# A change to a kernel

A Trainium2 kernel in raw Bass. Each change is traced through the code before it is run; then its result is given, and at the end why.

## The inputs

From the reference program:

~~~python
kernel_name = 'mk_pixart_resid_d1_seqx_r8_bc4d80'
~~~

The reference program's inputs, by name, type and shape:

~~~text
x: float32 [16, 128, 128]
ctx_1024: float32 [16, 128, 128]
cond_1024: float32 [16, 128]
L0_xcond_fusion_W: float32 [128, 256]
L0_xcond_fusion_b: float32 [128]
L0_xcond_ln_gamma: float32 [128]
L0_xcond_ln_beta: float32 [128]
L0_ffn_Wq: float32 [128, 128]
L0_ffn_bq: float32 [128]
L0_ffn_Wk: float32 [128, 128]
L0_ffn_bk: float32 [128]
L0_ffn_Wv: float32 [128, 128]
L0_ffn_bv: float32 [128]
L0_ffn_Wo: float32 [128, 128]
L0_ffn_bo: float32 [128]
L0_ffn_router_w: float32 [128, 1]
L0_ffn_router_b: float32 [1]
L0_ffn_W1: float32 [4, 128, 512]
L0_ffn_b1: float32 [4, 512]
L0_ffn_W2: float32 [4, 512, 128]
L0_ffn_b2: float32 [4, 128]
L0_ffn_ln1_g: float32 [128]
L0_ffn_ln1_b: float32 [128]
L0_ffn_ln2_g: float32 [128]
L0_ffn_ln2_b: float32 [128]
~~~

## The kernel

This version passes the check below. Parts that the changes do not touch are left out, as marked.

~~~python
from contextlib import ExitStack
import concourse.bass as bass
from concourse import mybir
F32 = mybir.dt.float32
BF16 = mybir.dt.bfloat16
F32R = mybir.dt.float32r
I32 = mybir.dt.int32
U32 = mybir.dt.uint32
ALU = mybir.AluOpType
ACT = mybir.ActivationFunctionType
AX = mybir.AxisListType
P = 128
CHUNK = 512
TPC = CHUNK // P
LAYERS = 4
NHEAD = 16
HD = P // NHEAD
NE = 4
DFF = 512
# ... lines 20 to 23 left out
RSQRT_STEPS = ((0.7038757896311395, 1.6818510386049268), (0.50000015752812, 1.5000004725843))
VW = 32
R_COND, R_GAMMA, R_BETA, R_FB, R_BQ, R_BK, R_G1, R_B1LN, R_BV, R_B1 = 0, 4, 5, 6, 7, 8, 9, 10, 11, 12
NVEC = R_B1 + NE * FC
STEPS = 8
HALVES = 2
ROW = 2 * P + 4
PHASES = ((1, 5), (2, 4), (3, 10))
PAIRS = STEPS // 2
def build(nc, x, ctx_w, cond, fusion_w, fusion_b, ln_gamma, ln_beta, wq, bq, wk, bk, wv, bv, wo, bo,
          router_w, router_b, w1, b1, w2, b2, ln1_g, ln1_b, ln2_g, ln2_b, out):
    B, S, D = x.shape
# ... lines 36 to 38 left out
    SCALE = float(HD) ** -0.5
    with ExitStack() as stack:
        def sb(name, shape, dt=F32):
            return stack.enter_context(nc.sbuf_tensor(name, shape, dt))
        def sem(name):
            return stack.enter_context(nc.semaphore(name))
        scores = stack.enter_context(nc.psum_tensor("scores", [P, 4, 512], F32))
        bank = [scores[:, i, :] for i in range(4)]
        bank += [stack.enter_context(nc.psum_tensor(f"bank{i}", [P, 512], F32)) for i in range(4, 8)]
        x_rows = sb("x_rows", [P, NT, P])
        ident = sb("ident", [P, P])
        rw_s = sb("rw_s", [P, 1])
# ... lines 51 to 57 stand in the diff
        fwT = sb("fwT", [P, 2, P])
        vec_rows = sb("vec_rows", [NVEC, P])
        vec = sb("vec", [P, NVEC])
        wq_s, wk_s, wv_s, wo_s = (sb(n, [P, P]) for n in ("wq_s", "wk_s", "wv_s", "wo_s"))
        w1_s, w2_s = sb("w1_s", [P, NE * DFF]), sb("w2_s", [P, NE * DFF])
        rb_bc = sb("rb_bc", [P, 1])
# ... lines 64 to 67 left out
        with nc.sbuf_tensor("early", [P, 4, 4 * CHUNK], F32) as early:
            pass
        second_stacks = sb("second_stacks", [P, 2, NHEAD // 4, CHUNK], F32R)
        late = sb("late", [P, 2 * 4 * CHUNK])
# ... lines 72 to 83 left out
        neg_gamma, neg_beta = sb("neg_gamma", [P, 1]), sb("neg_beta", [P, 1])
        fus = sb("fus", [P, CHUNK])
        x1 = fus[:, :].rearrange("p (t c) -> p t c", c=P)
        xn = sb("xn", [P, TPC, P])
        xnb = sb("xnb", [P, 2, TPC, P])
        xnT = sb("xnT", [P, CHUNK])
# ... lines 90 to 95 stand in the diff
        def v_block(t, hh):
            at = (t * NHEAD + hh) * VW
            return v_z[:, at:at + VW]
        def v_dims(j):
            at = j * (VW + HD)
            return v_z[:, at:at + TPC * 4 * 4 * VW].rearrange("p (n y) -> p n y", y=4 * VW)[:, :, 0:HD]
        mneg = sb("mneg", [P, 2, 4, 32], BF16)
        mnegT = sb("mnegT", [P, 2, P], BF16)
        probs = sb("probs", [P, 2, NHEAD, P])
        max_banks, exp_banks = (scores[:, at:at + 2, :].rearrange("p i (j q) -> p i j q", q=P) for at in (0, 2))
        sums = sb("sums", [P, P])
        att = sb("att", [P, CHUNK])
# ... lines 108 to 117 left out
        def phase_of(i):
            return sum(at <= i for at in first_slot[1:])
# ... lines 120 to 122 left out
        k_spread, q_spread = (nc.dram_tensor(n, [NG - 1, NHEAD // 4, P, CHUNK], F32) for n in ("key_stacks", "query_stacks"))
# ... lines 124 to 130 left out
        before = sb("before", [P, NT + 1, NE])
# ... lines 132 to 149 left out
        hid = space[:, 0:1024].rearrange("p (i c) -> p i c", i=2)
        hidT = space[:, 1024:2048].rearrange("p (i c) -> p i c", i=2)
        space = h[1]
        xs = space[:, 0:512].rearrange("p (i c) -> p i c", i=4)
        acc = space[:, 512:1024].rearrange("p (i c) -> p i c", i=4)
        acc_st = space[:, 1024:1048].rearrange("p (i c) -> p i c", i=4)
# ... lines 156 to 168 stand in the diff
        tile_in = [sem(f"tile_in{i}") for i in range(NS)]
        scattered = [s[f"scattered{g}"] for g in range(NG)]
        def col(r):
            return vec[:, r:r + 1]
        def tiles(ap):
            return ap.rearrange("p (t c) -> p t c", c=P)
        def chunk_of(k):
            c = (k % STEPS) // 2
            return slice(c * CHUNK, (c + 1) * CHUNK)
# ... lines 178 to 186 left out
        def wait(eng, name, value):
            if not isinstance(value, int) or value > 0:
                eng.wait_ge(s[name], value)
        def token_stats(dve, ch, src, slot, first=0, between=None):
            for i in range(TPC):
                last = dve.bn_stats(st[:, slot, first + i, :], src(i))
# ... lines 193 to 196 left out
        class Coefficients:
# ... lines 198 to 214 left out
            def link(self, i):
# ... lines 216 to 235 left out
                if i < 11:
                    step, j = divmod(i - 5, 3)
                    half, one_and_half = RSQRT_STEPS[step]
# ... lines 239 to 247 left out
        def normalise(dve, dst, src, slot, first=0, between=None):
# ... lines 249 to 266 left out
        def _(sp):
            xr = x.rearrange("b s d -> s b d")
            r = 0
            for v in (cond[0:LAYERS, :], ln_gamma, ln_beta, fusion_b, bq, bk, ln1_g, ln1_b, bv,
                      b1.rearrange("e (c d) -> (e c) d", d=P)):
                v2 = v if len(v.shape) == 2 else v.rearrange("(o d) -> o d", o=1)
                if r == 0:
                    sp.dma_start(x_rows[:, 0:TPC, :], xr[:, 0:TPC, :]).then_inc(x_in[0], 16)
                    sp.dma_start(ctx_rows[:, :, :], ctx_w[0:LAYERS].rearrange("l h i -> h l i")).then_inc(s["ctx_in"], 16)
                sp.dma_start(vec_rows[r:r + v2.shape[0], :], v2).then_inc(s["vec_in"], 16)
                r += v2.shape[0]
            for c in range(1, NG):
                sp.dma_start(x_rows[:, TPC * c:TPC * (c + 1), :], xr[:, TPC * c:TPC * (c + 1), :]).then_inc(x_in[c], 16)
            sp.dma_start(fw_rows[:, :, :], fusion_w.rearrange("h (a i) -> h a i", a=2)).then_inc(s["fw_in"], 16)
            for t, w in ((wq_s, wq), (wk_s, wk), (wv_s, wv), (wo_s, wo)):
                sp.dma_start(t[:, :], w).then_inc(s["attw_in"], 16)
            for t, v in ((bo_bc, bo), (g2_bc, ln2_g), (b2ln_bc, ln2_b), (rb_bc, router_b)):
                sp.dma_start(t[:, :], v.rearrange("(o d) -> o d", o=1).to_broadcast([P, v.shape[0]])).then_inc(s["bc_in"], 16)
            sp.dma_start(rw_s[:, :], router_w).then_inc(s["rw_in"], 16)
            sp.dma_start(w1_s[:, :].rearrange("d (e f) -> d e f", e=NE), w1.rearrange("e d f -> d e f")).then_inc(s["w1_in"], 16)
            for e in range(NE):
                sp.dma_start(w2_s[:, e * DFF:(e + 1) * DFF].rearrange("f (c d) -> f c d", d=P),
                             w2[e].rearrange("(c f) d -> f c d", f=P)).then_inc(s["w2_in"], 16)
            sp.wait_ge(s["blank_r"], 1)
            sp.dma_start(table.ap().rearrange("(k p) c -> p k c", p=P),
                         blank[:, :].unsqueeze(1).to_broadcast([P, ROWS // P, ROW])).then_inc(s["blanked"], 16)
            sp.wait_ge(s["prep_T"], 1)
            sp.dma_start(b2_bc, b2.rearrange("(o e) d -> o (e d)", o=1).to_broadcast([P, NE * P])).then_inc(s["b12_in"], 16)
            sp.wait_ge(s["s_ready"], LAYERS * STEPS)
            sp.dma_start(b1_bc, b1.rearrange("(o e) f -> o (e f)", o=1).to_broadcast([P, NE * DFF])).then_inc(s["b12_in"], 16)
# ... lines 297 to 303 stand in the diff
                sp.dma_start(stacks[g % 2][:, :, :].bitcast(F32), dram.ap()[g - 1].rearrange("j p c -> p j c")).then_inc(s[into], 16)
            for g in range(1, NG):
                if g == 1:
                    sp.wait_ge(s["h_ready"], LAYERS * STEPS)
                else:
                    sp.wait_ge(s["st_p"], HALVES * TPC * (g - 1))
                spread_rows(g, k_spread, k_hi, k_lo, (0, 1), (2, 3), "k_hi_r", "k_lo_r", "k_out", "k_in", k_st)
                spread_rows(g, q_spread, q_hi, q_lo, (0, 2), (1, 3), "q_hi_r", "q_lo_r", "q_out", "q_in", q_st)
            for i in range(NS):
                b = phase_of(i)
                if i == first_slot[b]:
                    sp.wait_ge(s["steer_r"], b + 1)
                    for g in range(PHASES[b - 1][0] + 1 if b else 0, PHASES[b][0] + 1):
                        sp.wait_ge(scattered[g], 16 * TPC)
                row = sp.value_load(steer[0:1, 2, i:i + 1], min_val=0, max_val=ROWS - P)
                sp.dma_start(sorted_tile(i), table.ap()[bass.ds(row, P), :]).then_inc(tile_in[i], 16)
            sp.wait_ge(s["out_done"], 16 * NS)
        @block.gpsimd
        def _(pool):
            pool.memset(ident[:, :], 0.0).then_inc(s["ident_done"], 1)
            pool.memset(ident_bf[:, :], 0.0).then_inc(s["ident_done"], 1)
            pool.wait_ge(s["ident_done"], 2)
            for m in (ident[:, :], ident_bf[:, :]):
                pool.affine_select(out=m, in_=m, compare_op=ALU.not_equal, fill=1.0, base=0,
                                   pattern=[[-1, P]], channel_multiplier=1).then_inc(s["ident_done"], 1)
            pool.memset(blank[:, :], 1.0).then_inc(s["blank_r"], 1)
            pool.memset(minus_half[:, :], -0.5)
            pool.memset(a_buf[0][:, :, :, 0:1], 0.0).then_inc(s["pool_init"], 1)
            pool.memset(a_buf[1][:, :, :, P - 1:P], 0.0).then_inc(s["pool_init"], 1)
            pool.memset(mneg[:, :, :, :], 0.0).then_inc(s["pool_init"], 1)
            pool.memset(ones_z[:, :, :], 0.0).then_inc(s["pool_init"], 1)
# ... lines 335 to 343 left out
            def layer_norm(l, j):
# ... lines 345 to 352 left out
                pool.tensor_tensor(ln_sum[:, :, :], pair_st[:, slot, :, 1:3], pair_st[:, slot, :, 4:6],
                                   ALU.add).then_inc(s["ln_p"], 1)
                after(1)
                pool.tensor_tensor(var4, diff, diff, ALU.mult).then_inc(s["ln_p"], 1)
                after(2)
                pool.tensor_scalar(v, ln_sum[:, :, 1], 4.0 / P, 4.0 * EPS, ALU.mult, ALU.add).then_inc(s["ln_p"], 1)
                after(4)
                pool.tensor_tensor(v, v, var4, ALU.add).then_inc(s["ln_p"], 1)
# ... lines 361 to 366 left out
                pool.tensor_scalar(pair_co[:, slot, 0, :], r, -2.0, 1.0, ALU.mult, ALU.mult).then_inc(s["ln_p"], 1)
                pool.tensor_tensor(pair_co[:, slot, 1, :], ln_sum[:, :, 0], r, ALU.mult).then_inc(s["ln_p"], 1)
# ... lines 369 to 380 left out
            pool.wait_ge(s["pool_init"], 4)
            for j in range(4):
                pool.memset(ones_z[:, j, j * HD:(j + 1) * HD], 1.0).then_inc(s["pool_init"], 1)
# ... lines 384 to 402 left out
            def coefficients(n, slot):
                def after(i):
                    pool.wait_ge(s["norm_p"], LINKS * n + i)
                diff, v, var4, r = (norm_tmp[:, i, :] for i in range(4))
                pool.wait_ge(s["norm_st_r"], n + 1)
                pool.tensor_tensor(diff, norm_st[:, slot, :, 1], norm_st[:, slot, :, 4], ALU.subtract).then_inc(s["norm_p"], 1)
                pool.tensor_tensor(norm_sum[:, :, :], norm_st[:, slot, :, 1:3], norm_st[:, slot, :, 4:6],
                                   ALU.add).then_inc(s["norm_p"], 1)
                after(1)
                pool.tensor_tensor(var4, diff, diff, ALU.mult).then_inc(s["norm_p"], 1)
                after(2)
                pool.tensor_scalar(v, norm_sum[:, :, 1], 4.0 / P, 4.0 * EPS, ALU.mult, ALU.add).then_inc(s["norm_p"], 1)
                after(4)
                pool.tensor_tensor(v, v, var4, ALU.add).then_inc(s["norm_p"], 1)
                after(5)
                pool.tensor_tensor(r, v, minus_half[:, 0:TPC], ALU.pow).then_inc(s["norm_p"], 1)
                after(6)
                pool.tensor_scalar(norm_co[:, slot, 0, :], r, 2.0, 1.0, ALU.mult, ALU.mult).then_inc(s["norm_p"], 1)
                pool.tensor_tensor(norm_co[:, slot, 1, :], norm_sum[:, :, 0], r, ALU.mult).then_inc(s["norm_p"], 1)
                after(8)
                pool.sem_inc(s["norm_co_r"], 1)
            def residual(g):
                pool.wait_ge(s["xn_r"], g + 1)
                wait(pool, "r1_r", g - 1)
                pool.tensor_tensor(xnb[:, g % 2, :, :], xn[:, :, :], bo_bc[:, :].unsqueeze(1).to_broadcast([P, TPC, P]),
                                   ALU.add).then_inc(s["xnb_r"], 1)
            def skip_rows(g):
                pool.wait_ge(s["x1_r"], g + 1)
                pool.tensor_tensor(pay[:, TPC * g:TPC * g + TPC, P:2 * P], x1[:, :, :],
                                   b2ln_bc[:, :].unsqueeze(1).to_broadcast([P, TPC, P]), ALU.add).then_inc(s["x1b_r"], 1)
            def running_counts(g):
                pool.wait_ge(s["mask_r"], g + 1)
                for t in range(TPC * g, TPC * g + TPC):
                    wait(pool, "cum_r", t)
                    pool.tensor_tensor(before[:, t + 1, :], before[:, t, :], mask[:, t, :], ALU.add).then_inc(s["cum_r"], 1)
            def scatter_rows(g, first=0, last=TPC):
                pool.wait_ge(s["place_r"], g + 1)
                pool.wait_ge(s["xh1_r"], g + 1)
                pool.wait_ge(s["x1b_r"], g + 1)
# ... lines 442 to 467 left out
            def spread(p):
                pool.wait_ge(s["acc_r"], min(2 * p + 2, NS))
                wait(pool, "acc_rs_r", p)
                pool.tensor_scalar(acc_var[:, :], acc_mv[:, p % 4, :, 1], EPS, 1.0, ALU.add, ALU.mult).then_inc(s["acc_p"], 1)
# ... lines 472 to 474 left out
            def put(i):
                pool.wait_ge(s["o_r"], i + 1)
                rows = sorted_tile(i)
                pool.indirect_dma_start(out.rearrange("b s d -> (b s) d"),
                                        bass.IndirectOffsetOnAxis(rows[:, 2 * P:2 * P + 1].bitcast(U32), 0),
                                        rows[:, 0:P], None, bounds_check=NT * P - 1, oob_is_err=False).then_inc(s["out_done"], 16)
# ... lines 481 to 494 left out
        def _(pe):
            def turn(dst, src, n=P):
                return pe.transpose(dst, src, ident[0:n, 0:n])
            pe.wait_ge(s["ident_done"], 4)
# ... lines 499 to 501 left out
            last.then_inc(s["prep_T"], 1)
            pe.wait_ge(s["vec_in"], 16 * 10)
            turn(bank[1][:, 0:NVEC], vec_rows[:, :], NVEC).then_inc(s["prep_T"], 1)
            def turn_x(c):
                pe.wait_ge(s["x_norm"], c + 1)
                for t in range(TPC):
                    last = turn(rows_bank(c)[:, t * P:(t + 1) * P], n_buf[:, c, t, :])
                last.then_inc(s["x_rowsT"], 1)
            def gate_in(l, k, layer0=False):
                n = l * STEPS + k
                if layer0:
                    wait(pe, "b_r", n - 2)
                    pe.wait_ge(s["x_cols"], k // 2 + 1)
# ... lines 515 to 521 left out
            def to_rows(l, k):
                n, m = l * STEPS + k, l * PAIRS + k // 2
                if l == 0 and 0 <= k < 4:
                    pe.wait_ge(s["x_cols"], k + 1)
# ... lines 526 to 528 left out
                src = h[k % 2][:, chunk_of(k)]
                for t in range(TPC):
                    dst = rows_bank(k)[:, t * P:(t + 1) * P]
# ... lines 532 to 538 left out
            def to_cols(l, k):
                n = l * STEPS + k
                wait(pe, *norm_done(l, k))
                wait(pe, "h_ready", n)
                for t in range(TPC):
                    last = turn(cols_bank[:, t * P:(t + 1) * P], n_buf[:, k % 4, t, :])
                last.then_inc(s["cols_ready"], 1)
            turn_x(0)
            pe.wait_ge(s["prep_cols"], 2)
            def window(l, j, first=0, last=PAIRS, layer0=False):
# ... lines 549 to 551 left out
                if first <= j - 3 < last:
                    to_cols(l, 2 * j - 6)
# ... lines 554 to 557 left out
                if first <= j - 3 < last:
                    to_cols(l, 2 * j - 5)
            for j in range(PAIRS):
# ... lines 561 to 563 left out
                if j == 1:
                    pe.wait_ge(s["fw_in"], 16)
                    for a in range(2):
                        last = turn(bank[6][:, a * P:(a + 1) * P], fw_rows[:, a, :])
                    last.then_inc(s["prep_T"], 1)
                    pe.wait_ge(s["prep_cols"], 3)
            for l in range(1, LAYERS):
                for j in range(PAIRS):
# ... lines 572 to 578 stand in the diff
                pe.matmul(dst[:, :], fwT[:, 1, :], h[1][:, g * CHUNK:(g + 1) * CHUNK], start=False,
# ... lines 580 to 586 stand in the diff
            def turn_xn(g, dst=bank[7]):
                pe.wait_ge(s["xn_r"], g + 1)
                for t in range(TPC):
                    last = turn(dst[:, t * P:(t + 1) * P], xn[:, t, :])
                last.then_inc(s["xnT_p"], 1)
            def keys(g, dst=bank[7]):
                pe.wait_ge(s["xnT_s"], g + 1)
                pe.matmul(dst[:, :], wk_s[:, :], xnT[:, :], start=True, stop=True).then_inc(s["k_p"], 1)
# ... lines 595 to 614 stand in the diff
                    last = pe.matmul(dst[:, t * P:(t + 1) * P], xnT[:, t * P:(t + 1) * P], wv_s[:, :],
                                     start=True, stop=True)
                last.then_inc(s["v_p"], 1)
# ... lines 618 to 631 stand in the diff
                (g, t), (g1, t1) = divmod(n, TPC), divmod(n + 1, TPC)
                pe.wait_ge(s["mT_s"], n + 1)
                wait(pe, "exp_r", HALVES * n + h)
                if more:
                    pe.wait_ge(s["mx_r"], HALVES * (n + 1) + h)
                    if t1 == 0:
                        pe.wait_ge(s["k_in"], 16 * g1)
                        pe.wait_ge(s["q_in"], 16 * g1)
                for j in range(4):
# ... lines 641 to 651 stand in the diff
                                         start=False, stop=True)
                if more:
                    top.then_inc(s["sc_p"], 1)
                last.then_inc(s["st_p"], 1)
            def turn_shift(n):
                pe.wait_ge(s["mx_r"], HALVES * (n + 1))
                pe.matmul(max_banks[:, 0, 0, :], mneg[:, n % 2, :, :].rearrange("p i c -> p (i c)"), ident_bf[:, :],
                          start=True, stop=True).then_inc(s["mT_p"], 1)
            def weighted_values(n):
                g, t = divmod(n, TPC)
                pe.wait_ge(s["exp_r"], HALVES * (n + 1))
# ... lines 663 to 665 left out
                for half in range(2):
                    for j in range(4):
                        for i in range(4):
                            hh = 4 * i + j
                            last = pe.matmul(bank[4][32 * i:32 * i + 32, half * P:(half + 1) * P],
                                             ones_z[:, j, :] if half else v_block(t, hh),
                                             probs[:, n % 2, hh, :], start=(j == 0), stop=(j == 3))
# ... lines 673 to 693 left out
            def ranks(g):
                pe.wait_ge(s["mask_r"], g + 1)
                pe.wait_ge(s["cum_r"], TPC * (g + 1))
                at = TPC * g
                pe.matmul(bank[5][:, 8:24], low_tri[:, :], mask[:, TPC * g:TPC * g + TPC, :].rearrange("p t e -> p (t e)"),
                          start=True, stop=False)
                last = pe.matmul(bank[5][:, 8:24], ones_f[:, :], before[:, at:at + TPC, :].rearrange("p t e -> p (t e)"),
                                 start=False, stop=True)
                if g in [last_group for last_group, _ in PHASES]:
                    last = pe.matmul(bank[5][:, 32:32 + NE], ones_f[:, :], before[:, at + TPC, :], start=True, stop=True)
                last.then_inc(s["rank_p"], 1)
            to_rows(LAYERS - 1, STEPS - 2)
            pe.wait_ge(s["h_ready"], (LAYERS - 1) * STEPS + 2)
            pe.wait_ge(s["b_r"], LAYERS * STEPS)
            fusion(0, bank[0])
            to_cols(LAYERS - 1, STEPS - 6)
            to_rows(LAYERS - 1, STEPS - 1)
            to_cols(LAYERS - 1, STEPS - 5)
            turn_fusion(0, bank[1])
            to_cols(LAYERS - 1, STEPS - 4)
            to_cols(LAYERS - 1, STEPS - 3)
            turn_xn(0, bank[0])
# ... lines 716 to 733 stand in the diff
                score_step(n, 0)
                if n == 0:
                    turn_fusion(1)
                if t == 1 and g < NG - 1:
                    keys(g + 1)
                if t == 2 and 1 <= g < NG - 1:
# ... lines 740 to 749 left out
                if t == 1 and g < NG - 1:
                    queries(g + 1)
# ... lines 752 to 757 left out
                if n + 1 < NT:
                    turn_shift(n + 1)
# ... lines 760 to 772 left out
            def hidden(i):
                at = chosen[i] = pe.value_load(steer[0:1, 0, i:i + 1], min_val=0, max_val=(NE - 1) * DFF)
# ... lines 775 to 786 left out
            def output(i):
                at = chosen.pop(i)
                dst = bank[(7, 4)[i % 2]][:, 0:P]
# ... lines 790 to 795 left out
                for c in range(FC):
                    last = pe.matmul(dst, hidT[:, i % 2, c * P:(c + 1) * P], w2_s[:, bass.ds(at + c * P, P)],
# ... lines 798 to 816 left out
                if i == 2:
                    router(NG - 1)
                if i == 3:
                    ranks(NG - 1)
        @block.scalar
        def _(act):
# ... lines 823 to 830 stand in the diff
            act.activation(vec[:, :], bank[1][:, 0:NVEC], ACT.Identity)
            act.activation(neg_gamma[:, :], bank[1][:, R_GAMMA:R_GAMMA + 1], ACT.Identity, scale=-1.0)
            act.activation(neg_beta[:, :], bank[1][:, R_BETA:R_BETA + 1], ACT.Identity, scale=-1.0)
            act.activation(gate_wT[:, :, P + 1], bank[1][:, R_COND:R_COND + LAYERS], ACT.Identity, scale=-1.0)
            act.activation(gate_wT[:, :, P], bank[1][:, R_COND:R_COND + LAYERS], ACT.Identity).then_inc(s["prep_cols"], 1)
            act.wait_ge(s["prep_cols"], 2)
            def x_cols(c):
                act.wait_ge(s["x_rowsT"], c + 1)
                act.activation(xT[:, c * CHUNK:(c + 1) * CHUNK], rows_bank(c)[:, :], ACT.Identity).then_inc(s["x_cols"], 1)
            def gates(l, k, layer0=False):
# ... lines 841 to 844 left out
                src = u_bank(k, layer0)[:, :]
                w = gate_wT[:, l]
                sign = 1.0 if layer0 else -1.0
                act.activation(keep_buf[:, i, :], src, ACT.Sigmoid, bias=w[:, P + 1:P + 2],
                               scale=-sign).then_inc(s["keep_r"], dirs)
                act.activation(src, src, ACT.Tanh, bias=w[:, P:P + 1], scale=sign).then_inc(s["gated"], dirs)
            def norm(l, k):
                wait(act, "coef", l * PAIRS + k // 2 + 1)
                wait(act, "cols_ready", l * STEPS + k - 3)
                slot, at = (k // 2) % PAIRS, TPC * (k % 2)
                for i in range(TPC):
                    last = act.activation(n_buf[:, k % 4, i, :], rows_bank(k)[:, i * P:(i + 1) * P], ACT.Identity,
                                          scale=pair_co[:, slot, 0, at + i:at + i + 1],
                                          bias=pair_co[:, slot, 1, at + i:at + i + 1])
                last.then_inc(s["n_act"], 1)
            def affine(l, k):
                wait(act, "cols_ready", l * STEPS + k + 1)
                act.activation(h[k % 2][:, chunk_of(k)], cols_bank[:, :], ACT.Identity,
                               scale=neg_gamma[:, :], bias=neg_beta[:, :]).then_inc(s["h_ready"], 1)
# ... lines 864 to 875 left out
            for j in range(PAIRS):
                window(0, j, layer0=True)
                for c in ((1, 2), (3,), (), ())[j]:
                    x_cols(c)
                if j == 1:
                    act.wait_ge(s["prep_T"], 3)
                    act.activation(fwT[:, :, :], bank[6][:, 0:2 * P].rearrange("p (a h) -> p a h", a=2),
                                   ACT.Identity).then_inc(s["prep_cols"], 1)
                if j == 3:
                    whole = v_z.shape[1] // P
                    act.activation(v_z[:, 0:whole * P].rearrange("p (n c) -> p n c", c=P), zeros.to_broadcast([P, whole, P]),
                                   ACT.Identity, scale=0.0).then_inc(s["vz_z"], 1)
                    act.activation(v_z[:, whole * P:], ident[:, 0:v_z.shape[1] - whole * P], ACT.Identity,
                                   scale=0.0).then_inc(s["vz_z"], 1)
            for l in range(1, LAYERS):
                for j in range(PAIRS):
                    window(l, j, first=-PAIRS)
            def fusion(g, src=bank[6]):
                act.wait_ge(s["fus_p"], g + 1)
                wait(act, "x1b_r", g)
                wait(act, "xn_r", g)
                act.activation(fus[:, :], src[:, :], ACT.Identity, scale=-1.0, bias=col(R_FB)).then_inc(s["fus_s"], 1)
            def xn_cols(g, src=bank[7]):
                act.wait_ge(s["xnT_p"], g + 1)
                wait(act, "v_p", g)
                act.activation(xnT[:, :], src[:, :], ACT.Identity).then_inc(s["xnT_s"], 1)
            def key_cols(g, src=bank[7]):
                act.wait_ge(s["k_p"], g + 1)
                wait(act, "k_out", 16 * 4 * (g - 1))
                act.activation(k_hi[:, :], src[:, :], ACT.Identity, bias=col(R_BK)).then_inc(s["k_hi_r"], 1)
            def query_cols(g, src=bank[6]):
# ... lines 907 to 920 stand in the diff
                if g == 0:
                    act.wait_ge(s["vz_z"], 2)
                for j in range(4):
                    src = bank[6][:, :].rearrange("p (n y) -> p n y", y=4 * HD)[:, :, j * HD:(j + 1) * HD]
                    last = act.activation(v_dims(j), src, ACT.Identity)
                last.then_inc(s["v_r"], 1)
            def shift_rows(n):
                act.wait_ge(s["mT_p"], n + 1)
                act.activation(mnegT[:, n % 2, :], max_banks[:, 0, 0, :], ACT.Identity).then_inc(s["mT_s"], 1)
# ... lines 930 to 937 stand in the diff
                               bias=col(R_B1LN)).then_inc(s["xaT_s"], 1)
            norm(LAYERS - 1, STEPS - 5)
            fusion(0, bank[0])
            affine(LAYERS - 1, STEPS - 6)
            norm(LAYERS - 1, STEPS - 3)
            affine(LAYERS - 1, STEPS - 5)
            affine(LAYERS - 1, STEPS - 4)
# ... lines 945 to 958 stand in the diff
            for n in range(NT):
                g, t = divmod(n, TPC)
                exp_half(n, 0)
                if t == 1 and g < NG - 1:
                    key_cols(g + 1)
# ... lines 964 to 970 left out
                if t == 1 and g < NG - 1:
                    query_cols(g + 1)
# ... lines 973 to 978 left out
            def tile_cols(i):
                act.wait_ge(s["xsT_p"], i + 1)
                wait(act, "y_p", i - 3)
                act.activation(xs[:, i % 4, :], bank[6][:, 0:P], ACT.Identity, scale=col(R_G1),
                               bias=col(R_B1LN)).then_inc(s["xs_r"], 1)
# ... lines 984 to 995 left out
        def _(dve):
# ... lines 997 to 999 left out
            def x_stats(chunks):
                for i, c in enumerate(chunks):
# ... lines 1002 to 1004 left out
            def x_norm(chunks, links):
                ch.then(links.finish())
                for i, c in enumerate(chunks):
                    normalise(dve, lambda t: n_buf[:, c, t, :], lambda t: x_rows[:, TPC * c + t, :],
                              2, TPC * i).then_inc(s["x_norm"], 1)
            for chunks in ((0,), (1, 2)):
                x_norm(chunks, x_stats(chunks))
            dve.wait_ge(s["pool_init"], 2)
            def masks():
                dve.wait_ge(s["ident_done"], 4)
                dve.reduce_sum(row32[:, :], ident[:, :].rearrange("p (i c) -> p c i", c=32),
# ... lines 1016 to 1027 stand in the diff
                wait(dve, "gated", n + dirs)
                wait(dve, "s_ready", n)
                dve.scalar_tensor_tensor(out=b_bank[:, :], in0=keep_buf[:, i, :], scalar=1.0, in1=u_bank(k, layer0)[:, :],
                                         op0=ALU.subtract, op1=ALU.mult).then_inc(s["b_r"], dirs)
            def scan(l, k, layer0=False):
                n, d = l * STEPS + k, k % 2
# ... lines 1034 to 1040 left out
                dve.tensor_tensor_scan(out_s, a, b, 0.0, ALU.mult, ALU.add).then_inc(s["s_ready"], 1)
# ... lines 1042 to 1048 left out
            def norm(l, k):
                wait(dve, "coef", l * PAIRS + k // 2 + 1)
                if l == 0 and k == 0:
                    dve.wait_ge(s["x_rowsT"], NG)
                wait(dve, "cols_ready", l * STEPS + k - 3)
                slot, at = (k // 2) % PAIRS, TPC * (k % 2)
# ... lines 1055 to 1059 left out
            def window(l, j, first=0, last=PAIRS, scans=True, layer0=False, side=None,
                       before_norm=no_link):
                rows, normed = first <= j - 1 < last, first <= j - 2 < last
# ... lines 1063 to 1092 left out
            class Norm:
# ... lines 1094 to 1101 left out
                def finish(self, ch, dst, name):
                    ch.then(self.co.finish())
                    normalise(dve, dst, self.src, 2).then_inc(s[name], 1)
            class SharedNorm:
                def __init__(self, n, slot, src):
                    self.n, self.slot, self.src = n, slot, src
                    for i in range(TPC):
                        last = dve.bn_stats(norm_st[:, slot, i, :], src(i))
                    last.then_inc(s["norm_st_r"], 1)
                def finish(self, dst, name):
                    dve.wait_ge(s["norm_co_r"], self.n + 1)
                    for i in range(TPC):
                        last = dve.tensor_scalar(dst(i), self.src(i), norm_co[:, self.slot, 0, i:i + 1],
                                                 norm_co[:, self.slot, 1, i:i + 1], ALU.mult, ALU.subtract)
                    last.then_inc(s[name], 1)
            def front_rows(g, fused=bank[7]):
                dve.wait_ge(s["fusT_p"], g + 1)
                x_g = x_rows[:, g * TPC:(g + 1) * TPC, :]
                dve.tensor_tensor(x1[:, :, :], tiles(fused[:, :]), x_g, ALU.add).then_inc(s["x1_r"], 1)
# ... lines 1121 to 1125 left out
            def finish_front(g, norm):
                wait(dve, "xnb_r", g)
                wait(dve, "xnT_p", g)
                norm.finish(xn_tile, "xn_r")
            window(LAYERS - 1, PAIRS, scans=False)
            front_rows(0, fused=bank[1])
# ... lines 1132 to 1142 stand in the diff
                dve.wait_ge(s["sc_p"], HALVES * n + h + 1)
                if h == 0:
                    wait(dve, "mT_p", n - 1)
                dve.tensor_reduce(mneg[:, n % 2, h::2, 0:4], max_banks, AX.X, ALU.max, negate=True).then_inc(s["mx_r"], 1)
            def attended(ch, n):
                g, t = divmod(n, TPC)
# ... lines 1149 to 1152 left out
                dve.tensor_tensor(att[:, t * P:(t + 1) * P], bank[4][:, 0:P], sums[:, :],
                                  ALU.mult).then_inc(s["att_r"], 1)
            def first_norm(g, n):
                dve.wait_ge(s["wo_p"], g + 1)
                dve.wait_ge(s["xnb_r"], g + 1)
                dve.tensor_tensor(r1[:, :, :], tiles(bank[5][:, :]), xnb[:, g % 2, :, :], ALU.add).then_inc(s["r1_r"], 1)
# ... lines 1159 to 1162 left out
            def route(ch, g):
                dve.wait_ge(s["key_p"], g + 1)
                ch.then(dve.tensor_scalar(key[:, :], bank[5][:, 0:TPC], rb_bc[:, :], None, ALU.add))
# ... lines 1166 to 1179 left out
            def steering(ch, b):
                n, at = PHASES[b][1], slice(first_slot[b], first_slot[b + 1])
# ... lines 1182 to 1184 left out
                if b:
                    dve.scalar_tensor_tensor(out=jump[:, :], in0=taken[:, 1:NE], scalar=float(REGION), in1=have[:, 0:NE - 1],
                                             op0=ALU.add, op1=ALU.subtract)
                    ch.then(dve.tensor_tensor(left[:, :], have[:, :], taken[:, :], ALU.subtract))
                else:
                    dve.tensor_scalar(jump[:, :], have[:, 0:NE - 1], -1.0, float(REGION), ALU.mult, ALU.add)
                    ch.then(dve.tensor_copy(left[:, :], have[:, :]))
                for e in range(1, NE - 1):
                    ch.then(dve.tensor_tensor(left[:, e:e + 1], left[:, e:e + 1], left[:, e - 1:e], ALU.add))
                ch.then(dve.tensor_tensor(past[:, 0:n, :], per_slot[0:1, 0:n, :],
                                          left[:, 0:NE - 1].unsqueeze(1).to_broadcast([1, n, NE - 1]), ALU.is_ge))
                ch.then(dve.tensor_tensor(shift[:, 0:n, :], past[:, 0:n, :],
                                          jump[:, :].unsqueeze(1).to_broadcast([1, n, NE - 1]), ALU.mult))
                dve.tensor_reduce(expert[:, 0:n], past[:, 0:n, :], AX.X, ALU.add)
                ch.then(dve.tensor_reduce(moved[:, 0:n], shift[:, 0:n, :], AX.X, ALU.add))
                if b:
                    dve.scalar_tensor_tensor(out=steer[:, 2, at], in0=moved[:, 0:n], scalar=taken[:, 0:1], in1=row0[0:1, 0:n],
                                             op0=ALU.add, op1=ALU.add)
                else:
                    dve.tensor_tensor(steer[:, 2, at], moved[:, 0:n], row0[0:1, 0:n], ALU.add)
                dve.tensor_scalar(steer[:, 0, at], expert[:, 0:n], float(DFF), None, ALU.mult)
                dve.tensor_scalar(steer[:, 1, at], expert[:, 0:n], float(P), None, ALU.mult).then_inc(s["steer_r"], 1)
                if b + 1 == len(PHASES):
                    return
                ch.then(dve.tensor_scalar(cut[:, b, 1:NE], left[:, 0:NE - 1], float(P * n), None, ALU.min))
                if b:
                    ch.then(dve.tensor_tensor(fresh[:, :], cut[:, b, 1:NE + 1], cut[:, b, 0:NE], ALU.subtract))
                    ch.then(dve.tensor_tensor(taken[:, :], taken[:, :], fresh[:, :], ALU.add))
                else:
# ... lines 1214 to 1227 stand in the diff
                if n + 1 < NT:
                    maxima(n + 1, 0)
                if n == 0:
                    front_rows(1)
                    front, norms = SharedNorm(0, 0, x1_tile), 1
                if t == 1 and g < NG - 1:
                    low_keys(g + 1)
# ... lines 1235 to 1238 left out
                if n + 1 < NT:
                    maxima(n + 1, 1)
# ... lines 1241 to 1245 left out
                if t == 1:
                    if g < NG - 1:
                        low_queries(g + 1)
# ... lines 1249 to 1265 left out
            def biased(i):
                at = chosen[i]
                dve.wait_ge(s["hid_p"], i + 1)
                wait(dve, "hidT_p", i - 1)
                dve.tensor_tensor(hid[:, i % 2, :], bank[i % 2][:, :], b1_bc[:, bass.ds(at * FC, DFF)], ALU.add).then_inc(s["hid_r"], 1)
            def gathered(ch, i):
                at = chosen.pop(i)
# ... lines 1273 to 1276 left out
            def finished(ch, i):
                dve.wait_ge(s["acc_rs_r"], i // 2 + 1)
                rows = sorted_tile(i)
# ... lines 1280 to 1282 left out
                dve.scalar_tensor_tensor(out=rows[:, 0:P], in0=acc[:, i % 4, :], scalar=acc_rs[:, i // 2 % 4, i % 2:i % 2 + 1],
                                         in1=rows[:, P:2 * P], op0=ALU.mult, op1=ALU.add).then_inc(s["o_r"], 1)
# ... lines 1285 to 1327 left out
~~~

## The check

Each version is built for the chip and then run in the instruction-level simulator with its race detector on. The run must end, and the outputs must be finite and agree with the reference within bounds. A version can fail by a data race, a semaphore race, a deadlock, NaN or inf, wrong values, a read of memory that it has not written, or a refusal by the build. The simulator fills memory that was never written with NaN and refuses most reads of bytes that still belong to an earlier tile.

## Change 1, to the kernel above

~~~diff
--- before.py
+++ after.py
@@ -51,7 +51,7 @@
         ident_bf = sb("ident_bf", [P, P], BF16)
         row32 = sb("row32", [P, 32])
         pick = sb("pick", [P, 4, P], BF16)
-        sel = sb("sel", [P, 4, NHEAD // 4, P], F32R)
+        own = sb("own", [P, 4])
         ctx_rows = sb("ctx_rows", [P, LAYERS, P])
         gate_wT = sb("gate_wT", [P, LAYERS, P + 2])
         fw_rows = sb("fw_rows", [P, 2, P])
@@ -90,6 +90,7 @@
         q_hi, q_lo, k_hi, k_lo = (sb(n, [P, CHUNK], F32R) for n in ("q_hi", "q_lo", "k_hi", "k_lo"))
         q_st, k_st = ([sb(n, [P, NHEAD // 4, CHUNK], F32R), second_stacks[:, i, :, :]]
                       for i, n in enumerate(("q_st", "k_st")))
+        q_own, k_cols = sb("q_own", [P, 4, CHUNK]), sb("k_cols", [P, CHUNK])
         v_z = sb("v_z", [P, TPC * NHEAD * VW + 3 * (VW + HD)])
         ones_z = sb("ones_z", [P, 4, VW])
         bv_cols = sb("bv_cols", [P, P])
@@ -156,13 +157,13 @@
         acc_mv = space[:, 1048:1064].rearrange("p (k i c) -> p k i c", k=4, i=2)
         acc_var, acc_rs = space[:, 1064:1066], space[:, 1066:1074].rearrange("p (k i) -> p k i", k=4)
         names = """x_in0 x_in1 x_in2 x_in3 ctx_in vec_in fw_in rw_in attw_in bc_in b12_in w1_in w2_in out_done
-        ident_done pool_init sel_z vz_z mask_done x_norm x_rowsT x_cols prep_T prep_cols
+        ident_done pool_init vz_z mask_done x_norm x_rowsT x_cols prep_T prep_cols
         u_ready keep_r gated b_r decay s_ready rows_ready st_r ln_p coef n_dve n_act cols_ready h_ready dve1
         fus_p fus_s fusT_p x1_r xn_r xnT_p xnT_s q_p q_hi_r q_lo_r k_p k_hi_r k_lo_r v_p v_r
-        ks_p ks_act qs_p qs_act xnb_r x1b_r norm_st_r norm_p norm_co_r
+        xnb_r x1b_r norm_st_r norm_p norm_co_r
         sc_p mx_r mT_p mT_s st_p exp_r pv_p att_r bv_c bvo_p bo_r wo_p r1_r xh1_r xh1T_p xaT_s key_p mask_r
         blank_r blanked consts cum_r rank_p place_r scattered0 scattered1 scattered2 scattered3 steer_r
-        k_out k_in q_out q_in
+        k0_r q0_r k_out k_in q_out q_in
         xsT_p xs_r hid_p hid_r hidT_p relu_r y_p acc_r acc_p acc_rs_r o_r dve2""".split()
         s = {n: sem(n) for n in names}
         x_in = [s[f"x_in{i}"] for i in range(NG)]
@@ -297,7 +298,7 @@
             def spread_rows(g, dram, whole, rest, whole_at, rest_at, whole_r, rest_r, out, into, stacks):
                 spread = dram.ap()[g - 1].rearrange("j (i b d) c -> b (j i) d c", i=4, b=4)
                 for src, planes, ready in ((whole, whole_at, whole_r), (rest, rest_at, rest_r)):
-                    sp.wait_ge(s[ready], g + 1)
+                    sp.wait_ge(s[ready], g)
                     for b in planes:
                         sp.dma_start(spread[b], src[:, :].bitcast(F32)).then_inc(s[out], 16)
                 sp.wait_ge(s[out], 16 * 4 * g)
@@ -572,7 +573,7 @@
                     window(l, j, first=-PAIRS)
             def fusion(g, dst=bank[6]):
                 if g:
-                    pe.wait_ge(s["q_lo_r"], g)
+                    wait(pe, "q_lo_r", g - 1)
                     pe.wait_ge(s["h_ready"], LAYERS * STEPS)
                     pe.wait_ge(s["s_ready"], LAYERS * STEPS)
                 pe.matmul(dst[:, :], fwT[:, 0, :], h[0][:, g * CHUNK:(g + 1) * CHUNK], start=True, stop=False)
@@ -580,7 +581,7 @@
                           stop=True).then_inc(s["fus_p"], 1)
             def turn_fusion(g, dst=bank[7]):
                 pe.wait_ge(s["fus_s"], g + 1)
-                wait(pe, "k_lo_r", g)
+                wait(pe, "k_lo_r", g - 1)
                 for t in range(TPC):
                     last = turn(dst[:, t * P:(t + 1) * P], fus[:, t * P:(t + 1) * P])
                 last.then_inc(s["fusT_p"], 1)
@@ -595,20 +596,6 @@
             def queries(g, dst=bank[6]):
                 wait(pe, "v_r", g)
                 pe.matmul(dst[:, :], wq_s[:, :], xnT[:, :], start=True, stop=True).then_inc(s["q_p"], 1)
-            def stack_keys():
-                for j in range(4):
-                    if j == 0:
-                        pe.wait_ge(s["k_lo_r"], 1)
-                        pe.wait_ge(s["q_lo_r"], 1)
-                    for lo, src in enumerate((k_hi, k_lo)):
-                        last = pe.matmul(bank[j][:, :], sel[:, lo, j, :], src[:, :], start=(lo == 0), stop=(lo == 1))
-                    last.then_inc(s["ks_p"], 1)
-            def stack_queries():
-                for j in range(4):
-                    pe.wait_ge(s["ks_act"], j + 1)
-                    for lo, src in enumerate((q_hi, q_lo)):
-                        last = pe.matmul(bank[j][:, :], sel[:, 2 + lo, j, :], src[:, :], start=(lo == 0), stop=(lo == 1))
-                    last.then_inc(s["qs_p"], 1)
             def values(g, dst=bank[6]):
                 pe.wait_ge(s["fus_s"], min(g + 2, NG))
                 for t in range(TPC):
@@ -618,14 +605,19 @@
             def head_rows(h, i, t):
                 at = 32 * (2 * i + h)
                 return slice(at, at + 32), slice(t * P, (t + 1) * P)
+            def operands(g, rows, j, at):
+                if g == 0:
+                    return q_own[rows, j, at], k_cols[rows, at]
+                return q_st[g % 2][rows, j, at], k_st[g % 2][rows, j, at]
             def maxima_of(n, h):
                 g, t = divmod(n, TPC)
                 wait(pe, "mx_r", HALVES * n + h)
                 for j in range(4):
+                    pe.wait_ge(s["q0_r"], j + 1)
                     for i in range(2):
                         rows, at = head_rows(h, i, t)
-                        last = pe.matmul(max_banks[:, i, j, :], q_st[g % 2][rows, j, at], k_st[g % 2][rows, j, at],
-                                         start=True, stop=True)
+                        q, k = operands(g, rows, j, at)
+                        last = pe.matmul(max_banks[:, i, j, :], q, k, start=True, stop=True)
                 last.then_inc(s["sc_p"], 1)
             def score_step(n, h):
                 more = n + 1 < NT
@@ -641,11 +633,11 @@
                     for i in range(2):
                         if more:
                             rows, at = head_rows(h, i, t1)
-                            top = pe.matmul(max_banks[:, i, j, :], q_st[g1 % 2][rows, j, at], k_st[g1 % 2][rows, j, at],
-                                            start=True, stop=True)
+                            q, k = operands(g1, rows, j, at)
+                            top = pe.matmul(max_banks[:, i, j, :], q, k, start=True, stop=True)
                         rows, at = head_rows(1 - h, i, t)
-                        pe.matmul(exp_banks[:, i, j, :], k_st[g % 2][rows, j, at], q_st[g % 2][rows, j, at],
-                                  start=True, stop=False)
+                        q, k = operands(g, rows, j, at)
+                        pe.matmul(exp_banks[:, i, j, :], k, q, start=True, stop=False)
                     for i in range(2):
                         rows, at = head_rows(1 - h, i, t)
                         last = pe.matmul(exp_banks[:, i, j, :], pick[rows, j, :], mnegT[rows, n % 2, :],
@@ -716,18 +708,16 @@
             pe.wait_ge(s["attw_in"], 64)
             keys(0, bank[1])
             queries(0, bank[0])
-            to_cols(LAYERS - 1, STEPS - 2)
-            to_cols(LAYERS - 1, STEPS - 1)
-            pe.wait_ge(s["mask_done"], 3)
-            stack_keys()
-            stack_queries()
             pe.wait_ge(s["bv_c"], 1)
             pe.matmul(bank[4][:, 0:P], bv_cols[:, :], wo_s[:, :], start=True, stop=True).then_inc(s["bvo_p"], 1)
-            pe.wait_ge(s["qs_act"], 4)
+            to_cols(LAYERS - 1, STEPS - 2)
+            pe.wait_ge(s["k0_r"], 1)
             maxima_of(0, 0)
+            maxima_of(0, 1)
+            to_cols(LAYERS - 1, STEPS - 1)
+            turn_shift(0)
             fusion(1)
-            maxima_of(0, 1)
-            turn_shift(0)
+            pe.wait_ge(s["mask_done"], 2)
             pe.wait_ge(s["pool_init"], 8)
             for n in range(NT):
                 g, t = divmod(n, TPC)
@@ -823,8 +813,6 @@
             act.wait_ge(s["ident_done"], 4)
             act.activation(key[:, :], ident[:, 0:TPC], ACT.Sigmoid)
             zeros = ident[:, :].unsqueeze(1)
-            act.activation(sel[:, :, :, :].rearrange("p a j c -> p (a j) c"), zeros.to_broadcast([P, NHEAD, P]),
-                           ACT.Identity, scale=0.0).then_inc(s["sel_z"], 1)
             act.wait_ge(s["prep_T"], 1)
             act.activation(gate_wT[:, :, 0:P], tiles(bank[0][:, :]), ACT.Identity).then_inc(s["prep_cols"], 1)
             act.wait_ge(s["prep_T"], 2)
@@ -907,14 +895,9 @@
                 act.wait_ge(s["q_p"], g + 1)
                 wait(act, "q_out", 16 * 4 * (g - 1))
                 act.activation(q_hi[:, :], src[:, :], ACT.Identity, bias=col(R_BQ)).then_inc(s["q_hi_r"], 1)
-            def key_stacks():
-                for j in range(4):
-                    act.wait_ge(s["ks_p"], j + 1)
-                    act.activation(k_st[0][:, j, :], bank[j][:, :], ACT.Identity).then_inc(s["ks_act"], 1)
-            def query_stacks():
-                for j in range(4):
-                    act.wait_ge(s["qs_p"], j + 1)
-                    act.activation(q_st[0][:, j, :], bank[j][:, :], ACT.Identity).then_inc(s["qs_act"], 1)
+            def own_keys():
+                act.wait_ge(s["k_p"], 1)
+                act.activation(k_cols[:, :], bank[1][:, :], ACT.Identity, bias=col(R_BK)).then_inc(s["k0_r"], 1)
             def value_rows(g):
                 act.wait_ge(s["v_p"], g + 1)
                 wait(act, "pv_p", TPC * g)
@@ -930,8 +913,13 @@
             def exp_half(n, h):
                 wait(act, "pv_p", n - 1)
                 act.wait_ge(s["st_p"], HALVES * n + h + 1)
-                act.activation(probs[:, n % 2, 1 - h::2, :].rearrange("p (j i) q -> p j i q", i=2),
-                               exp_banks.rearrange("p i j q -> p j i q"), ACT.Exp, scale=SCALE).then_inc(s["exp_r"], 1)
+                if n < TPC:
+                    dst = probs[:, n % 2, :, :].rearrange("p (i h j) q -> p h i j q", i=2, j=4)[:, 1 - h]
+                    src = exp_banks
+                else:
+                    dst = probs[:, n % 2, 1 - h::2, :].rearrange("p (j i) q -> p j i q", i=2)
+                    src = exp_banks.rearrange("p i j q -> p j i q")
+                act.activation(dst, src, ACT.Exp, scale=SCALE).then_inc(s["exp_r"], 1)
             def xa_cols(g):
                 act.wait_ge(s["xh1T_p"], g + 1)
                 act.activation(xaT[:, :], bank[5][:, :], ACT.Identity, scale=col(R_G1),
@@ -945,14 +933,11 @@
             norm(LAYERS - 1, STEPS - 2)
             norm(LAYERS - 1, STEPS - 1)
             affine(LAYERS - 1, STEPS - 3)
+            act.activation(bv_cols[:, :], ident[:, :], ACT.Identity, scale=0.0, bias=col(R_BV)).then_inc(s["bv_c"], 1)
             xn_cols(0, bank[0])
-            key_cols(0, bank[1])
-            query_cols(0, bank[0])
+            own_keys()
             affine(LAYERS - 1, STEPS - 2)
             affine(LAYERS - 1, STEPS - 1)
-            key_stacks()
-            act.activation(bv_cols[:, :], ident[:, :], ACT.Identity, scale=0.0, bias=col(R_BV)).then_inc(s["bv_c"], 1)
-            query_stacks()
             act.activation(sums[:, 0:TPC], ident[:, 0:TPC], ACT.Exp)
             fusion(1)
             shift_rows(0)
@@ -1016,12 +1001,8 @@
                                AX.X).then_inc(s["mask_done"], 1)
                 dve.wait_ge(s["mask_done"], 1)
                 dve.tensor_copy(pick[:, :, :], row32[:, 0:4].unsqueeze(2).to_broadcast([P, 4, P])).then_inc(s["mask_done"], 1)
-                dve.wait_ge(s["sel_z"], 1)
-                eye = ident[:, :].rearrange("p (h d) -> p h d", d=HD).unsqueeze(2).to_broadcast([P, NHEAD, 2, HD])
-                for i, b in enumerate((slice(0, 2), slice(2, 4), slice(0, 4, 2), slice(1, 4, 2))):
-                    blocks = sel[:, i, :, :].rearrange("p j (i b d) -> p (j i) b d", b=4, d=HD)[:, :, b, :]
-                    last = dve.tensor_scalar(blocks, eye, 1.0, None, ALU.mult)
-                last.then_inc(s["mask_done"], 1)
+                dve.tensor_reduce(own[:, :], ident[:, :].rearrange("p (i j d) -> p j i d", j=4, d=HD), AX.XY,
+                                  ALU.add).then_inc(s["mask_done"], 1)
             def inflow(l, k, layer0=False):
                 n, i = l * STEPS + k, k % 4
                 dirs = 2 if layer0 else 1
@@ -1132,11 +1113,11 @@
             front = Norm(ch, x1_tile)
             window(LAYERS - 1, PAIRS + 1, scans=False, before_norm=lambda: front.finish(ch, xn_tile, "xn_r"))
             def low_keys(g, src=bank[7]):
-                dve.wait_ge(s["k_hi_r"], g + 1)
+                dve.wait_ge(s["k_hi_r"], g)
                 dve.scalar_tensor_tensor(out=k_lo[:, :], in0=src[:, :], scalar=col(R_BK), in1=k_hi[:, :].bitcast(F32),
                                          op0=ALU.add, op1=ALU.subtract).then_inc(s["k_lo_r"], 1)
             def low_queries(g, src=bank[6]):
-                dve.wait_ge(s["q_hi_r"], g + 1)
+                dve.wait_ge(s["q_hi_r"], g)
                 dve.scalar_tensor_tensor(out=q_lo[:, :], in0=src[:, :], scalar=col(R_BQ), in1=q_hi[:, :].bitcast(F32),
                                          op0=ALU.add, op1=ALU.subtract).then_inc(s["q_lo_r"], 1)
             def maxima(n, h):
@@ -1214,14 +1195,16 @@
                     ch.then(dve.tensor_tensor(taken[:, :], cut[:, b, 1:NE + 1], cut[:, b, 0:NE], ALU.subtract))
             ch = Chain(dve, s["dve2"])
             masks()
-            low_keys(0, bank[1])
-            low_queries(0, bank[0])
+            dve.wait_ge(s["q_p"], 1)
+            dve.wait_ge(s["mask_done"], 3)
+            for j in range(4):
+                dve.tensor_scalar(q_own[:, j, :], bank[0][:, :], col(R_BQ), own[:, j:j + 1], ALU.add, ALU.mult).then_inc(s["q0_r"], 1)
             dve.wait_ge(s["pool_init"], 4)
+            for half in range(HALVES):
+                maxima(0, half)
             dve.wait_ge(s["bc_in"], 16 * 4)
             dve.wait_ge(s["bvo_p"], 1)
             dve.tensor_tensor(bo_bc[:, :], bank[4][:, 0:P], bo_bc[:, :], ALU.add).then_inc(s["bo_r"], 1)
-            for half in range(HALVES):
-                maxima(0, half)
             dve.wait_ge(s["consts"], 2 + 2 * NE + 3 + len(PHASES) + 2 * (len(PHASES) - 1))
             for n in range(NT):
                 g, t = divmod(n, TPC)
~~~

### Trace

1. Hunks in diff order.
- `sel` (4·4·128·4 = 8192 bytes per partition) goes; `own` [P,4] comes.
- `q_own` [P,4,512] and `k_cols` [P,512] are added, 10240 bytes per partition.
- Names: `sel_z ks_p ks_act qs_p qs_act` go, `k0_r q0_r` come.
- `spread_rows` waits for `g` instead of `g + 1`.
- `fusion` and `turn_fusion` wait for `g - 1` on `q_lo_r` and `k_lo_r`.
- `stack_keys` and `stack_queries` go.
- `operands` is added; `maxima_of` gains `pe.wait_ge(s["q0_r"], j + 1)`; `score_step` uses `operands`.
- The PE prologue is reordered: `bvo_p` earlier, `maxima_of(0, 1)` and `turn_shift(0)` before `fusion(1)`.
- ACT: the `sel` clear goes, `own_keys` replaces the stack copies, `exp_half` gets two layouts, `bv_c` moves up.
- DVE: `own` replaces `sel`; `low_keys` and `low_queries` wait for `g`; four `q_own` instructions increment `q0_r`; `maxima(0, half)` moves before `bo_r`.

2. Space. The additions are 10256 bytes, less 8192 removed, so 2064 bytes per partition of growth. The total cannot be formed from the printed lines. The semaphore list shrinks by three.

3. Does group 0 now name heads correctly? Partition p belongs to head p // 8. Block b = 2i + h covers heads 4b to 4b + 3. `own` is `ident` viewed as `(i j d)` and summed over i and d, so `own[p, j]` is 1 where (p // 8) % 4 = j. `q_own[rows, j]` against all of `k_cols[rows]` therefore yields head 4(2i + h) + j. In `exp_half` for n < 4 the view `(i h j)` puts head 8i + 4h + j at `[:, 1 - h]`, with the remaining order `i j q` that `exp_banks` has. For n = 4 onward, plane j and block 2i + h give head 4j + 2i + h, which `1 - h::2` split as `(j i)` matches. At the crossing, n = 3, `score_step` takes `operands(1, ...)` for the new maxima and `operands(0, ...)` for the exponent side. The shift in `mneg[:, n % 2, h::2, 0:4]` is by block and j, and `pick` selects row j of each block, so it is indifferent to the head numbering. The arithmetic holds.

4. Are the `own` and `q_own` operands legal and ordered? `masks` gives `mask_done` its increments 1 (row32), 2 (pick) and 3 (own), and DVE waits for 3 before the first `q_own`; the same-engine read of `own` is thus covered by a semaphore. The input `bank[0]` is one PSUM tensor, and both pointer scalars are fp32 SBUF. PE waits for `mask_done` 2 before it reads `pick`, and `q0_r` already follows 3. Those reads are covered.

5. Counts with group 0 removed. `key_cols` first runs for g = 1 and makes `k_hi_r` 1; `low_keys(1)` waits for 1 and makes `k_lo_r` 1; `spread_rows(1)` waits for 1 on both. At g = 3 all three stand at 3. `turn_fusion(2)` needs `k_lo_r` 1, which is the drain of group 1's keys out of bank 7. `fusion(2)` needs `q_lo_r` 1 in the same way. `wait(act, "k_out", 64 * (g - 1))` is vacuous for g = 1 and 64 for g = 2. The counts agree.

6. Does the new prologue deadlock? PE waits for `bv_c`, which ACT now issues before `xn_cols(0, ...)`, and `keys(0)` already needed `xnT_s`. PE's `k0_r` comes from `own_keys`, which needs `k_p` 1, already issued. `maxima_of(0, 1)` needs `mx_r` 1 from DVE, which needs only `sc_p` 1, `q_p`, `mask_done` and `pool_init`. `turn_shift(0)` needs `mx_r` 2. ACT then runs `fusion(1)` before `shift_rows(0)`; PE's `turn_shift(0)` does not need ACT and PE's `fusion(1)` needs `h_ready` 32, produced earlier on ACT. No cycle appears in the printed lines. Whether `bank[4]` for `bvo_p` overlaps a window bank is decided in left-out lines.

7. Which bank holds the raw queries while `q_own` is made? `queries(0, bank[0])` writes `bank[0]`, which is `scores[:, 0, :]`. DVE then runs, for j = 0 to 3, `dve.tensor_scalar(q_own[:, j, :], bank[0][:, :], ...)`, each reading all 512 columns and adding 1 to `q0_r`. The maxima go to `max_banks`, built as `scores[:, at:at + 2, :]` with `at` = 0, so `max_banks[:, 0, j, :]` is `bank[0]` columns 128j to 128j + 127, and `max_banks[:, 1]` is `bank[1]`.

8. First trip of `maxima_of(0, 0)`: `wait(pe, "mx_r", 0)` is vacuous. At j = 0 PE waits for `q0_r` ≥ 1, which the first `q_own` instruction alone satisfies. It then issues the matmul for i = 0 into `bank[0]` columns 0 to 127. DVE still has j = 1, 2 and 3 to run, each reading those columns. At j = 1 PE waits for 2 and overwrites columns 128 to 255, with DVE's j = 2 and 3 reads outstanding. Only at j = 3 does the wait for 4 cover every reader.

9. Could another wait order them? PE's preceding waits are `attw_in`, `xnT_s`, `bv_c`, those of `to_cols(3, 6)` and `k0_r`. `k0_r` protects `bank[1]`, since ACT's `own_keys` finishes reading it first. The `to_cols` waits are on normalisation results and `h_ready`, which the window work produces and which do not depend on `q_own`; DVE issues `q_own` only after the windows and `masks`. On DVE no wait in the `q_own` loop holds PE back. The removed path held PE by `qs_act` 4 before `maxima_of(0, 0)`, and before that by `q_lo_r` 1 inside `stack_keys`; both have gone. The PSUM page of the Trainium skill says a TensorE write and a VectorE read of one bank and quadrant at once raise a collision, and that guarding goes by bank. Here even the bytes coincide.

10. Other banks: `maxima_of(0, 1)` waits for `mx_r` 1, so DVE's reduce has drained the first half. `turn_shift(0)` waits for `mx_r` 2 before writing `max_banks[:, 0, 0, :]`. Within a half, i = 0 and i = 1 use different row tiles and different banks. These hold.

11. Weighing: the head mapping, counts and absence of a cycle support the change. Against it, PE's write of `bank[0]` after `q0_r` ≥ 1 is unordered with DVE's j = 1 to 3 reads of that bank, on every schedule. Corrupted queries would be a consequence, but the race should be met first. The forecast is a data race on PSUM bank 0.

Verdict before the run: it fails with a data race (chance of passing: 4 in 100).

### Result

The version failed with a data race.

~~~text
PsumBankConflict: PSUM bank conflict (core 0): PE WRITE(scores) and the earlier DVE READ(scores) both use PSUM bank 0, partitions 0-31, and nothing orders them: the earlier instruction is DVE instruction #324 and engine PE is only synchronized with DVE instructions through #321.
Prior Instruction I-5644 : DVE TensorScalarPtr out=[dt.float32@q_own_set+1536:[[2048, 128], [1, 512]]] in=[dt.float32@scores_set:[[2048, 128], [1, 512]], dt.float32@vec_set+7:[[28, 128], [1, 1]], dt.float32@own_set+3:[[4, 128], [1, 1]]] op0=AluOpType.add reverse0=False op1=AluOpType.mult reverse1=False apply_transpose=False is_tensor_scalar_addr=False is_scalar_tensor_tensor=False is_tensor_tensor_scan=False negate_second_output=False  update:S[q0_r]++1
Current Instruction I-1796 :  PE Matmult wait:S[q0_r]>=1 out=[dt.float32@scores_set:[[2048, 128], [1, 128]]] in=[dt.float32@k_cols_set:[[512, 32], [1, 128]], dt.float32@q_own_set:[[2048, 32], [1, 128]]] start_tensor_calc=True stop_tensor_calc=True tile_size=(32, 128) tile_position=(0, 0) 
~~~

## Trying a fix

Step 8 found this race. DVE #324, writing `q_own_set+1536`, is the j = 3 reader of bank 0; PE's `q0_r` >= 1 reaches only #321, the j = 0 reader. PE needs all four `q0_r` increments before its first `max_banks` write, so the wait belongs above the loop.

~~~diff
--- before.py
+++ after.py
@@ -613,6 +613,6 @@
                 g, t = divmod(n, TPC)
                 wait(pe, "mx_r", HALVES * n + h)
+                pe.wait_ge(s["q0_r"], 4)
                 for j in range(4):
-                    pe.wait_ge(s["q0_r"], j + 1)
                     for i in range(2):
                         rows, at = head_rows(h, i, t)
~~~

All four `q_own` reads of bank 0 now finish before `maxima_of(0, 0)` writes it. DVE makes the four increments without needing `sc_p`, so no cycle arises, and no space is added. `bo_r` now follows `maxima(0, half)`, but `score_step(0, 1)` waits for `mx_r` 3, which follows that read of bank 4. The remaining risk is the earlier `bvo_p` write to bank 4, whose other users stand partly in left-out lines. A pass is likely. Chance of passing: 84 in 100.

The patched version passed the check.

The pass confirms in the simulator that waiting for `q0_r` 4 above the loop orders the four reads of bank 0 before PE's first write there; it was not run on a chip. This cures the race. It gives up the overlap of the first maxima with the later `q_own` instructions. The forecast's doubt about `bvo_p` and bank 4, which rests on left-out lines, raised no failure.

## Why change 1 failed

A semaphore count that marks one produced slice ready does not mark the source shared by all slices free. Before the change, one DVE instruction, `low_queries(0, bank[0])`, was the last to read the raw queries, after ACT's `query_cols(0, bank[0])`, so `q_lo_r` 1 in `stack_keys` meant both.

The PSUM page of the Trainium skill says such a collision gives wrong reads; on a chip, raw queries could also be overwritten before DVE has read them (not run).

The trace in hindsight. The forecast was right, and steps 7 to 9 decided it: the bank alias, the wait of 1 and the search for another ordering wait hold. Recounted, 10256 - 8192 = 2064 bytes and three fewer semaphores agree. Step 3 has a slip in `h`: for n < 4 the index `[:, 1 - h]` selects heads 8i + 4(1 - h) + j, not 8i + 4h + j; these are the heads that `head_rows(1 - h, i, t)` feeds to `exp_banks`, so its conclusion stands. Read with the same `h`, its clause for n = 4 onward has the same slip: `1 - h::2` holds heads 4j + 2i + (1 - h), which are again the ones fed to `exp_banks`. The pass of the patched version, which leaves the rest of the change alone, settles for the simulator the doubts on head order, counts, deadlock and space (steps 2 to 6). Step 6 said openly that the use of `bank[4]` by earlier windows lies in left-out lines.

To carry over. When a consumer's waits are split per slice of a producer loop, check that each write the consumer makes is ordered after every producer instruction that reads the memory it lands on. In PSUM that memory is the bank and the 32-partition quadrant, not only the same bytes.
